# A change to a kernel

A Trainium2 kernel in Tile for eight cores. Each change is traced through the code before it is run; then its result is given, and at the end why.

## The inputs

From the reference program:

~~~python
kernel_name = 'mk_seq_postln_d1_jaxref_r4_ce4fcf'
_drawn_inputs = setup_float32
def setup_float32(seed: int=0):
    np.random.seed(seed)
    _w = jnp.asarray
    def _L0_attn_setup():
        import jax, jax.numpy as jnp
        import numpy as np
        B, N, D = (2, 512, 256)
        H, FD, HD = (16, 16, 64)
        ENC = 128
        EPS = 1e-12
        RD = 4.0
        RRD = 2.0
        R2 = float(np.sqrt(2.0))
        def taylor_exp(x):
            x2 = (x[..., :, None] * x[..., None, :]).reshape(*x.shape[:-1], FD * FD) / R2
            return jnp.concatenate([jnp.ones_like(x[..., :1]), x / RRD, x2 / RD], axis=-1)
        key = jax.random.key(0)
        ks = jax.random.split(key, 7)
        s = 1.0 / np.sqrt(D)
        x = jax.random.normal(ks[0], (B, N, D), dtype=jnp.float32)
        Wq = jax.random.normal(ks[1], (H * FD, D), dtype=jnp.float32) * s
        Wk = jax.random.normal(ks[2], (H * FD, D), dtype=jnp.float32) * s
        Wv = jax.random.normal(ks[3], (H * HD, D), dtype=jnp.float32) * s
        Wk_enc = jax.random.normal(ks[4], (H * FD, D), dtype=jnp.float32) * s
        Wv_enc = jax.random.normal(ks[5], (H * HD, D), dtype=jnp.float32) * s
        Wout = jax.random.normal(ks[6], (D, H * HD), dtype=jnp.float32) * s
        return {'x': x, 'Wq': Wq, 'Wk': Wk, 'Wv': Wv, 'Wk_enc': Wk_enc, 'Wv_enc': Wv_enc, 'Wout': Wout}
    _L0_attn_in = _L0_attn_setup()
    def _L0_ffn_setup():
        import jax, jax.numpy as jnp
        import numpy as np
        E, H, I = (8, 256, 1024)
        B, S = (4, 512)
        key = jax.random.key(0)
        k0, k1, k2, k3 = jax.random.split(key, 4)
        s = 0.02
        return {'hidden_states': jax.random.normal(k0, (B, S, H), dtype=jnp.float32), 'w1': jax.random.normal(k1, (E, H, I), dtype=jnp.float32) * s, 'b1': jnp.zeros((E, I), dtype=jnp.float32), 'w2': jax.random.normal(k2, (E, I, H), dtype=jnp.float32) * s, 'b2': jnp.zeros((E, H), dtype=jnp.float32), 'wr': jax.random.normal(k3, (H, E), dtype=jnp.float32) * s, 'br': jnp.zeros((E,), dtype=jnp.float32)}
    _L0_ffn_in = _L0_ffn_setup()
    _d = {'L0_attn_x': _L0_attn_in['x'], 'L0_attn_Wq': _L0_attn_in['Wq'], 'L0_attn_Wk': _L0_attn_in['Wk'], 'L0_attn_Wv': _L0_attn_in['Wv'], 'L0_attn_Wk_enc': _L0_attn_in['Wk_enc'], 'L0_attn_Wv_enc': _L0_attn_in['Wv_enc'], 'L0_attn_Wout': _L0_attn_in['Wout'], 'L0_ffn_w1': _L0_ffn_in['w1'], 'L0_ffn_b1': _L0_ffn_in['b1'], 'L0_ffn_w2': _L0_ffn_in['w2'], 'L0_ffn_b2': _L0_ffn_in['b2'], 'L0_ffn_wr': _L0_ffn_in['wr'], 'L0_ffn_br': _L0_ffn_in['br']}
    _x0 = _d['L0_attn_x']
    _d['L0_attn_x'] = jax.random.normal(jax.random.fold_in(jax.random.key(0), 1), (8, 512, 256), dtype=_x0.dtype)
    del _x0
    return _d
def setup_float32(seed=0):
    import zlib
    import numpy as np
    out = dict(_drawn_inputs(seed))
    spreads = {'L0_ffn_b1': (0.0, 0.409), 'L0_ffn_b2': (0.0, 0.1), 'L0_ffn_br': (0.0, 0.1)}
    factors = {}
    for name, (base, spread) in spreads.items():
        noise = np.random.default_rng([zlib.crc32(name.encode()), seed]).standard_normal(out[name].shape)
        drawn = base * np.exp(spread * noise) if base else spread * noise
        out[name] = jnp.asarray(drawn.astype(out[name].dtype))
    for name, factor in factors.items():
        out[name] = (out[name] * factor).astype(out[name].dtype)
    return out
def setup_inputs():
    return {k: jnp.asarray(v).astype(jnp.bfloat16) for k, v in setup_float32(0).items()}
~~~

## The kernel

This version passes the check below.

~~~python
from collections import deque
import concourse.bass as bass
from concourse import mybir
from concourse.masks import make_identity
from concourse.replica_groups import PhysicalAddress, get_dma_mask_from_physical, logical_to_physical_core_id
DT = mybir.dt
AF = mybir.ActivationFunctionType
ALU = mybir.AluOpType
BF = DT.bfloat16
F32 = DT.float32
AX = mybir.AxisListType
P = 128
NT = 4
D = 256
H = 16
HD = 64
E = 8
I = 1024
def input_shard_spec():
    return {"L0_attn_x": (("core_a", "core_b", "hbm"), None, None)}
def kernel(tc, ins, outs):
    nc = tc.nc
    out = outs[0]
    from contextlib import ExitStack
    with ExitStack() as st:
        cp = st.enter_context(tc.tile_pool(name="const", bufs=1))
        wk = st.enter_context(tc.tile_pool(name="work", bufs=2))
        body(tc, nc, ins, out, cp, wk)
def body(tc, nc, ins, out, cp, wk):
    ET = mybir.EngineType
    pid = nc.sync.partition_id()
    with tc.manual_schedule(engines={ET.PE}):
        with tc.tile_pool(name="psum", bufs=1, space=bass.MemoryType.PSUM) as ps:
            ctx = attention(tc, nc, ins, cp, wk, ps)
    with tc.manual_schedule(engines={ET.PE, ET.DVE, ET.Activation, ET.Pool}):
        with tc.tile_pool(name="psum2", bufs=1, space=bass.MemoryType.PSUM) as ps:
            with tc.collective(replica_groups=[list(range(8))], shared_outs=[ctx["every"][:]], sems=NT) as cc:
                mine = ffn(tc, nc, cc, cp, wk, ps, **ctx)
    write(tc, nc, pid, out, mine, ctx["every"])
def attention(tc, nc, ins, cp, wk, ps):
    V, S, G, T = nc.vector, nc.scalar, nc.gpsimd, nc.tensor
    x_d = ins["L0_attn_x"]
    g = lambda n: ins["L0_" + n][:]
    def ct(shape, dt, name):
        return cp.tile(shape, dt, name=name)
    uid = [0]
    def psS(dt=F32, shape=None):
        uid[0] += 1
        return ps.tile(shape or [P, 1024], dt, name=f"S{uid[0]}", tag="S", bufs=2)
    def psY(dt=F32, shape=None):
        uid[0] += 1
        return ps.tile(shape or [P, 512], dt, name=f"Y{uid[0]}", tag="Y", bufs=3)
    def psM(dt=F32, shape=None):
        uid[0] += 1
        return ps.tile(shape or [P, 512], dt, name=f"M{uid[0]}", tag="M", bufs=1)
    warm = ct([P, 512], BF, "warm")
    wsc = ct([P, 8], F32, "wsc")
    def keep_warm(n, w=512):
        p_ = psY()
        for _ in range(n):
            T.matmul(p_[:, 0:w], lhsT=warm[:, 0:P], rhs=warm[:, 0:w], start=True, stop=True, skip_group_check=True)
    V.memset(warm[:], 0.0)
    hm4 = ct([P, 4], F32, "hm4")
    hm = ct([P, 8], F32, "hm")
    V.memset(hm[:], 1.0)
    G.affine_select(hm[:], hm[:], pattern=[[-16, 8]], compare_op=ALU.is_ge, fill=0.0, base=0, channel_multiplier=1)
    G.affine_select(hm[:], hm[:], pattern=[[16, 8]], compare_op=ALU.is_ge, fill=0.0, base=15, channel_multiplier=-1)
    V.tensor_tensor(hm4[:], hm[:, 0:4], hm[:, 4:8], ALU.add)
    ident = ct([P, P], BF, "ident")
    make_identity(nc, ident[:])
    ones = ct([P, 512], BF, "ones")
    V.memset(ones[:], 1.0)
    tris = ct([P, P], BF, "tris")
    G.affine_select(tris[:], ones[:, 0:P], pattern=[[1, P]], compare_op=ALU.is_ge, fill=0.0, base=-1, channel_multiplier=-1)
    mhalf = ct([P, 1], F32, "mhalf")
    V.memset(mhalf[:], -0.5)
    iota_h = ct([P, 512], DT.float16, "iota_h")
    G.iota(iota_h[:], pattern=[[1, 512]], base=1, channel_multiplier=0, allow_small_or_imprecise_dtypes=True)
    iota8 = ct([P, E], DT.uint32, "iota8")
    S.activation(wsc[:], warm[:, 0:8], AF.Gelu)
    xT = ct([P, 2, 512], BF, "xT")
    wqT = ct([P, 2, D], BF, "wqT")
    wkT = ct([P, 2, D], BF, "wkT")
    wkeT = ct([P, 2, D], BF, "wkeT")
    wvT = ct([P, 2, 1024], BF, "wvT")
    wveT = ct([P, 2, 1024], BF, "wveT")
    WO = ct([P, 8, 272], BF, "WO")
    for d_, s_ in ((xT, x_d[0]), (wqT, g("attn_Wq")), (wkT, g("attn_Wk")), (wkeT, g("attn_Wk_enc")),
                   (wveT, g("attn_Wv_enc")), (wvT, g("attn_Wv")), (WO[:, :, 0:256], g("attn_Wout"))):
        nc.sync.dma_start_transpose(out=d_[:, :, :], in_=s_)
    wr = ct([P, 2, E], BF, "wr")
    nc.sync.dma_start(out=wr[:], in_=g("ffn_wr").rearrange("(t p) e -> p t e", p=P))
    br_p = ct([P, E], BF, "br_p")
    G.memset(br_p[:], 0.0)
    nc.sync.dma_start(out=br_p[0:1, :], in_=g("ffn_br").rearrange("(o e) -> o e", o=1))
    b1 = ct([P, I], BF, "b1")
    G.memset(b1[:], 0.0)
    b2 = ct([E, D], BF, "b2")
    nc.sync.dma_start(out=b1[0:E, :], in_=g("ffn_b1"))
    nc.sync.dma_start(out=b2[:], in_=g("ffn_b2"))
    wo = ct([P, 2, 1024], BF, "wo")
    nc.sync.dma_start(out=wo[:], in_=g("attn_Wout").rearrange("(t p) d -> p t d", p=P))
    w1 = [ct([P, 2, I], BF, f"w1_{e}") for e in range(E)]
    w2 = [ct([P, 8, D], BF, f"w2_{e}") for e in range(E)]
    for e in range(E):
        nc.sync.dma_start(out=w1[e][:], in_=g("ffn_w1")[e].rearrange("(k p) i -> p k i", p=P))
        nc.sync.dma_start(out=w2[e][:], in_=g("ffn_w2")[e].rearrange("(k p) d -> p k d", p=P))
    keep_warm(7)
    qf = ct([P, 2, 512], BF, "qf")
    kT = ct([P, 2, 512], BF, "kT")
    keT = ct([P, 2, P], BF, "keT")
    qm = [wk.tile([P, 4, 512], BF, name=f"qm{t}", tag="qm") for t in range(2)]
    def proj_qk(w_, t, n_):
        p_ = psY()
        for dk in range(2):
            T.matmul(p_[:, 0:n_], lhsT=w_[:, dk, t * P:(t + 1) * P], rhs=xT[:, dk, 0:n_], start=dk == 0, stop=dk == 1)
        return p_[:, 0:n_]
    def mask_q(t):
        for h in range(4):
            V.tensor_scalar(qm[t][:, h, :], qf[:, t, :], hm4[:, h:h + 1], None, ALU.mult)
    qp = [proj_qk(wqT, t, 512) for t in range(2)]
    V.tensor_copy(qf[:, 0, :], qp[0])
    S.copy(qf[:, 1, :], qp[1])
    mask_q(0)
    for t in range(2):
        S.copy(kT[:, t, :], proj_qk(wkT, t, 512))
    for t in range(2):
        S.copy(keT[:, t, :], proj_qk(wkeT, t, P))
    V.tensor_scalar(iota8[:], iota_h[:, 0:E], -1.0, None, ALU.add)
    vt = [ct([P, H, 65], BF, f"v{m}") for m in range(5)]
    for m in range(5):
        G.memset(vt[m][:, :, 64:65], 1.0)
    def v_half(m, hf):
        def f():
            p_ = psY()
            w_, tt = (wveT, 0) if m == 0 else (wvT, m - 1)
            for dk in range(2):
                T.matmul(p_[:], lhsT=xT[:, dk, tt * P:(tt + 1) * P], rhs=w_[:, dk, hf * 512:(hf + 1) * 512],
                         start=dk == 0, stop=dk == 1)
            (V.tensor_copy if hf else S.copy)(vt[m][:, 8 * hf:8 * hf + 8, 0:64], p_[:].rearrange("p (h e) -> p h e", e=64))
        return f
    every = ct([P, 8, NT, D], BF, "every")
    G.memset(every[:], 0.0)
    IW = ct([P, 2, 264], BF, "IW")
    lc = ct([P, 2, E], F32, "lc")
    G.memset(IW[:], 0.0)
    for dk in range(2):
        G.tensor_copy(IW[:, dk, dk * P:(dk + 1) * P], ident[:])
        G.tensor_copy(IW[:, dk, 256:264], wr[:, dk, :])
    b2T = ct([P, 2, E], F32, "b2T")
    b1T = ct([P, 8, E], F32, "b1T")
    def prep():
        p_ = psM()
        for k in range(8):
            for dk in range(2):
                T.matmul(p_[:, k * E:(k + 1) * E], lhsT=wo[:, dk, k * P:(k + 1) * P], rhs=wr[:, dk, :], start=dk == 0, stop=dk == 1)
        for dk in range(2):
            T.matmul(p_[:, 64:72], lhsT=ones[:, 0:P], rhs=wr[:, dk, :], start=dk == 0, stop=dk == 1)
        T.matmul(p_[:, 72:80], lhsT=ones[:, 0:P], rhs=br_p[:], start=True, stop=True)
        for m in range(8):
            T.matmul(p_[:, 128 + m * E:128 + (m + 1) * E], lhsT=b1[:, m * P:(m + 1) * P], rhs=ident[:, 0:E], start=True, stop=True)
        for m in range(2):
            T.matmul(p_[:, 192 + m * E:192 + (m + 1) * E], lhsT=b2[:, m * P:(m + 1) * P], rhs=ident[0:E, 0:E], start=True, stop=True)
        V.tensor_copy(WO[:, :, 256:264], p_[:, 0:64].rearrange("p (k e) -> p k e", e=E))
        V.tensor_copy(lc[:], p_[:, 64:80].rearrange("p (k e) -> p k e", e=E))
        V.tensor_copy(b1T[:], p_[:, 128:192].rearrange("p (k e) -> p k e", e=E))
        V.tensor_copy(b2T[:], p_[:, 192:208].rearrange("p (k e) -> p k e", e=E))
    yn = [wk.tile([P, 1024], BF, name=f"yn{j}", tag="yn", bufs=2) for j in range(NT)]
    yes = [ct([P, 2, 512], BF, f"ye{i_}") for i_ in range(2)]
    for y_ in yes:
        G.memset(y_[:], 0.0)
    x1b = ct([P, NT, D], BF, "x1b")
    oh = ct([P, NT, 2, E], BF, "oh")
    gate = ct([P, NT], F32, "gate")
    dl = ct([P, NT], F32, "dl")
    ORDER = (1, 2, 3, 0)
    fill = deque()
    Atiles, R, N = {}, {}, {}
    NA = 14
    def do_fill(budget):
        while fill and budget > 0:
            c_, f_ = fill.popleft()
            if f_ is not None:
                f_()
            budget -= c_
    def score_unit(j, t, m):
        s_ = psS()
        k_ = keT[:, t, :] if m == 0 else kT[:, t, (m - 1) * P:m * P]
        for q_ in range(2):
            rows = slice(64 * q_, 64 * q_ + 64)
            T.matmul(s_[:, q_ * 512:(q_ + 1) * 512], lhsT=k_[rows], rhs=qm[t][rows, :, j * P:(j + 1) * P],
                     start=True, stop=True)
        uid[0] += 1
        a_ = wk.tile([P, 8, P], BF, name=f"A{uid[0]}", tag="A", bufs=NA)
        S.activation(a_[:], s_[:].rearrange("p (h n) -> p h n", n=P), AF.Square, bias=1.0, scale=0.25)
        V.tensor_scalar(a_[:], a_[:], 1.0, None, ALU.add)
        if m == j + 1:
            G.affine_select(a_[:], a_[:], pattern=[[0, 8], [1, P]], compare_op=ALU.is_ge, fill=0.0, base=0, channel_multiplier=-1)
        Atiles[(j, t, m)] = a_
    def av_group(j, t, half):
        y_ = psY()
        yv = y_[:, 0:260].rearrange("p (h e) -> p h e", e=65)
        h0 = t * 8 + half * 4
        def head(i_):
            def f():
                for m in range(j + 2):
                    T.matmul(yv[:, i_, :], lhsT=Atiles[(j, t, m)][:, half * 4 + i_, :], rhs=vt[m][:, h0 + i_, :],
                             start=m == 0, stop=m == j + 1, skip_group_check=True)
            return f
        items = [(33 * (j + 2), head(i_)) for i_ in range(4)]
        def norm():
            z_ = wk.tile([P, 4], F32, name=f"z{j}_{t}_{half}", tag="z", bufs=4)
            V.tensor_scalar(z_[:], yv[:, :, 64], 2e-12, None, ALU.add)
            V.reciprocal(z_[:], z_[:])
            V.tensor_tensor(yn[j][:, h0 * 64:(h0 + 4) * 64].rearrange("p (h e) -> p h e", e=64), yv[:, :, 0:64],
                            z_[:].unsqueeze(2).broadcast_to([P, 4, 64]), ALU.mult)
        return items + [(0, norm)]
    def post(j):
        yT = wk.tile([P, 8, P], BF, name=f"yT{j}", tag="yT", bufs=2)
        st_ = wk.tile([P, 6], F32, name=f"st{j}", tag="st", bufs=2)
        mv = wk.tile([P, 2], F32, name=f"mv{j}", tag="mv", bufs=2)
        rs = wk.tile([P, 1], F32, name=f"rs{j}", tag="rs", bufs=2)
        nm = wk.tile([P, 1], F32, name=f"nm{j}", tag="nm", bufs=2)
        lg = wk.tile([P, E], F32, name=f"lg{j}", tag="lg", bufs=2)
        l2 = wk.tile([P, E], F32, name=f"l2{j}", tag="l2", bufs=2)
        mx = wk.tile([P, 8], F32, name=f"mx{j}", tag="mx", bufs=2)
        mi = wk.tile([P, 8], DT.uint32, name=f"mi{j}", tag="mi", bufs=2)
        c = {}
        def tr(t):
            def f():
                t_ = psY(BF, [P, 1024]) if j not in ORDER[-2:] else psS(BF, [P, 2048])
                for k in range(4):
                    T.transpose(t_[:, k * P:(k + 1) * P], yn[j][:, (4 * t + k) * P:(4 * t + k + 1) * P], ident[:])
                (S.copy if j in ORDER[-2:] else V.tensor_copy)(yT[:, 4 * t:4 * t + 4, :], t_[:, 0:512].rearrange("p (a b) -> p a b", b=P))
            return f
        def proj(t):
            def f():
                if t == 0:
                    c["r"] = psM() if j != ORDER[-1] else psY()
                r_ = c["r"]
                if t == 0:
                    for dk in range(2):
                        T.matmul(r_[:, 0:264], lhsT=xT[:, dk, j * P:(j + 1) * P], rhs=IW[:, dk, :], start=dk == 0, stop=False)
                for k in range(4 * t, 4 * t + 4):
                    T.matmul(r_[:, 0:264], lhsT=yT[:, k, :], rhs=WO[:, k, 0:264], start=False, stop=k == 7)
            return f
        def stats():
            r_ = c["r"]
            V.bn_stats(st_[:], r_[:, 0:256])
            V.bn_aggr(mv[:], st_[:])
            V.tensor_scalar(rs[:], mv[:, 1:2], 1e-5, None, ALU.add)
            G.tensor_tensor(rs[:], rs[:], mhalf[:], ALU.pow)
            V.tensor_scalar(l2[:], lc[:, 0, :], mv[:, 0:1], None, ALU.mult)
            V.tensor_tensor(lg[:], r_[:, 256:264], l2[:], ALU.subtract)
        def route():
            r_ = c["r"]
            V.scalar_tensor_tensor(lg[:], lg[:], rs[:, 0:1], lc[:, 1, :], ALU.mult, ALU.add)
            V.scalar_tensor_tensor(nm[:], mv[:, 0:1], -1.0, rs[:], ALU.mult, ALU.mult)
            V.max(mx[:], lg[:])
            V.max_index(mi[:], mx[:], lg[:])
            V.tensor_tensor(oh[:, j, 0, :], iota8[:], mi[:, 0:1].broadcast_to([P, E]), ALU.is_equal)
            V.tensor_tensor(oh[:, j, 1, :], iota8[:], mi[:, 0:1].broadcast_to([P, E]), ALU.is_gt)
            V.tensor_tensor(dl[:, j:j + 1], mx[:, 0:1], mx[:, 1:2], ALU.subtract)
            S.activation(x1b[:, j, :], r_[:, 0:256], AF.Identity, scale=rs[:, 0:1], bias=nm[:, 0:1])
        return [(264, tr(0)), (264, tr(1))], [(810, proj(0)), (540, proj(1))], [(0, stats), (0, route)]
    for m, hf in ((0, 0), (1, 0), (2, 0), (0, 1), (1, 1), (2, 1)):
        fill.append((530, v_half(m, hf)))
    n_unit = 0
    ready, done, later = [], [], deque()
    for j in ORDER:
        for t in range(2):
            for m in [j + 1, *range(1, j + 1), 0]:
                score_unit(j, t, m)
                if n_unit == 0:
                    mask_q(1)
                n_unit += 1
                if n_unit > 3:
                    do_fill(800)
                for group in ready:
                    fill.extend(group)
                    if later:
                        fill.extend(later.popleft())
                if ready:
                    later.extend(done)
                    done = []
                ready = []
            ready = [av_group(j, t, half) for half in range(2)]
            if (j, t) == (ORDER[0], 0):
                fill.append((950, prep))
            if j == ORDER[0]:
                for hf in range(2):
                    fill.append((530, v_half(3 + t, hf)))
        if j == ORDER[-2]:
            last2 = post(j)
        elif j != ORDER[-1]:
            done = post(j)
    for stage in later:
        fill.extend(stage)
    do_fill(1e9)
    with tc.manual_schedule(engines={mybir.EngineType.DVE, mybir.EngineType.Activation}):
        val, cnf, meta = tail(tc, nc, ct, psY, ready, last2, post(ORDER[-1]), keep_warm, ORDER, oh, ones, warm, tris)
    return dict(yes=yes, x1b=x1b, oh=oh, gate=gate, dl=dl, val=val, cnf=cnf, meta=meta, iota_h=iota_h,
                ident=ident, ones=ones, warm=warm, w1=w1, w2=w2, b1=b1, b1T=b1T, b2T=b2T, mhalf=mhalf, every=every, NA=NA)
def tail(tc, nc, ct, psY, ready, post3, post0, keep_warm, ORDER, oh, ones, warm, tris):
    V, T = nc.vector, nc.tensor
    tr3, proj3, (stats3, route3) = post3
    tr0, proj0, (stats0, route0) = post0
    run = lambda *fs: [f() for _, f in fs]
    run(*tr3)
    for group in ready:
        run(*group)
    run(*proj3, tr0[0], tr0[1], proj0[0], proj0[1], stats3, route3, stats0, route0)
    keep_warm(8)
    rk = psY()
    cn = psY()
    T.matmul(rk[:, 0:32], lhsT=ones[:, 0:P], rhs=warm[:, 0:32], start=True, stop=False, skip_group_check=True)
    for jj in range(NT):
        j = ORDER[jj]
        for k in range(jj + 1, NT):
            T.matmul(rk[:, ORDER[k] * E:(ORDER[k] + 1) * E], lhsT=ones[:, 0:P], rhs=oh[:, j, 0, :], start=False,
                     stop=False, skip_group_check=True)
        T.matmul(cn[:, 0:16], lhsT=ones[:, 0:P], rhs=oh[:, j, :, :], start=jj == 0, stop=jj == NT - 1)
        T.matmul(rk[:, j * E:(j + 1) * E], lhsT=tris[:], rhs=oh[:, j, 0, :], start=False, stop=jj == NT - 1,
                 skip_group_check=True)
    meta = ct([1, 16], DT.int32, "meta")
    cnf = ct([P, 8], F32, "cnf")
    val = ct([P, NT, E], F32, "val")
    V.tensor_scalar(meta[:, 0:8], cn[0:1, 0:8], 1.0, None, ALU.max)
    V.tensor_copy(meta[:, 8:16], cn[0:1, 8:16])
    V.scalar_tensor_tensor(val[:], rk[:, 0:32].rearrange("p (j e) -> p j e", e=E), 1.0, oh[:, :, 0, :], ALU.add, ALU.mult)
    V.tensor_copy(cnf[:], cn[:, 8:16])
    keep_warm(4)
    return val, cnf, meta
def ffn(tc, nc, cc, cp, wk, ps, yes, x1b, oh, gate, dl, val, cnf, meta, iota_h, ident, ones, warm, w1, w2, b1, b1T,
        b2T, mhalf, every, NA):
    V, S, G, T = nc.vector, nc.scalar, nc.gpsimd, nc.tensor
    uid = [0]
    def ct(shape, dt, name):
        return cp.tile(shape, dt, name=name)
    def psU(dt=F32, shape=None):
        uid[0] += 1
        return ps.tile(shape or [P, 2, 512], dt, name=f"U{uid[0]}", tag="U", bufs=2)
    def psX(dt=F32, shape=None):
        uid[0] += 1
        return ps.tile(shape or [P, 2, 512], dt, name=f"X{uid[0]}", tag="X", bufs=1)
    def psD(dt=F32, shape=None):
        uid[0] += 1
        return ps.tile(shape or [P, 512], dt, name=f"D{uid[0]}", tag="D", bufs=2)
    def counts(eng):
        key = str(eng.engine)[-4:].replace(".", "_")
        cs = [eng.alloc_register(f"cs{i_}_{key}") for i_ in range(3)]
        for r_, v_ in zip(cs, (1, 512, 2)):
            eng.reg_mov(r_, v_)
        r = [eng.alloc_register(f"cnt{i_}_{key}") for i_ in range(E)]
        eng.load(r, meta[0:1, 0:E])
        return cs, r
    def shapes(eng, cs, r, base, pair, step=None):
        one, w_, two = cs
        step = step or one
        d2 = (w_, two) if pair else (one, one)
        sh = [eng.shape_register(base + e) for e in range(E)]
        for h_ in range(2):
            eng.move_shape(sh[4 * h_:4 * h_ + 4], [[(step, r[4 * h_ + e]), d2, (one, one), (one, one)] for e in range(4)])
        return sh
    def offsets(eng):
        ro = [eng.alloc_register(f"off{i_}_{eng.engine.name}") for i_ in range(E)]
        eng.load(ro, meta[0:1, E:2 * E])
        return [eng.snap(x_, min_val=0, max_val=512) for x_ in ro]
    cs_v, r_v = counts(V)
    sh_v1 = shapes(V, cs_v, r_v, 0, False)
    cs_p, r_p = counts(T)
    sh_pe = shapes(T, cs_p, r_p, 0, False)
    zero_p = T.alloc_register("zero_p")
    T.reg_mov(zero_p, 0)
    sh_pe0 = shapes(T, cs_p, r_p, E, False, zero_p)
    cs_a, r_a = counts(S)
    sh_a = shapes(S, cs_a, r_a, 0, True)
    sh_a1 = shapes(S, cs_a, r_a, E, False)
    def at(shape, name):
        return wk.tile(shape, BF, name=name, tag="A", bufs=NA)
    xes, hts, pes = {}, {}, {}
    pt2 = [at([P, 2, 512], f"PT{s}") for s in range(2)]
    PT = [pt2[s // 2][:, s % 2] for s in range(NT)]
    ysT = ct([P, 2, 1024], BF, "ysT")
    pm2 = [at([P, 2, 512], f"Pm{j}") for j in range(2)]
    Pm = [pm2[j // 2][:, j % 2] for j in range(NT)]
    sl8 = ct([P, NT, E], F32, "sl8")
    slot = ct([P, NT], F32, "slot")
    gt = ct([P, NT], F32, "gt")
    def pbuild(e):
        pe_ = wk.tile([P, NT, 512], BF, name=f"pe{e}", tag="pe", bufs=2)
        for j in range(NT):
            V.tensor_scalar(pe_[:, j, :].shape_from_register(sh_v1[e]), iota_h[:].shape_from_register(sh_v1[e]),
                            val[:, j, e:e + 1], None, ALU.is_equal)
        pes[e] = pe_
    def disp(e):
        s_ = psX()
        xes[e] = xe = wk.tile([P, 2, 512], BF, name=f"xe{e}", tag="xe", bufs=2)
        def mm(k, j):
            return lambda: T.matmul(s_[:, k, :].shape_from_register(sh_pe[e]), lhsT=x1b[:, j, k * P:(k + 1) * P],
                                    rhs=pes[e][:, j, :].shape_from_register(sh_pe[e]), start=j == 0, stop=j == NT - 1)
        def evac():
            V.tensor_copy(xe[:].shape_from_register(sh_v2[e]), s_[:].shape_from_register(sh_v2[e]))
        return [mm(k, j) for k in range(2) for j in range(NT)], evac
    def up(e, mp):
        if mp == 0:
            hts[e] = wk.tile([P, 8, 512], BF, name=f"ht{e}", tag="big", bufs=2)
        paired = mp % 2 == (e == E - 1)
        u_ = psU()
        mms = []
        for i_ in range(2):
            m = 2 * mp + i_
            o_ = u_[:, i_, :].shape_from_register(sh_pe[e])
            if paired:
                mms.append(lambda o_=o_, m=m: T.matmul(
                    o_, lhsT=b1[:, m * P:(m + 1) * P], rhs=ident[:, e:e + 1].broadcast_to([P, 512]).shape_from_register(sh_pe0[e]),
                    start=True, stop=False))
            for k in range(2):
                mms.append(lambda o_=o_, m=m, k=k: T.matmul(
                    o_, lhsT=w1[e][:, k, m * P:(m + 1) * P], rhs=xes[e][:, k, :].shape_from_register(sh_pe[e]),
                    start=not paired and k == 0, stop=k == 1))
        def gelu():
            if not paired:
                for i_ in range(2):
                    m = 2 * mp + i_
                    S.activation(hts[e][:, m, :].shape_from_register(sh_a1[e]), u_[:, i_, :].shape_from_register(sh_a1[e]), AF.Gelu,
                                 bias=b1T[:, m, e:e + 1])
                return
            S.activation(hts[e][:, 2 * mp:2 * mp + 2, :].shape_from_register(sh_a[e]), u_[:].shape_from_register(sh_a[e]), AF.Gelu)
        return mms, gelu
    def down(e):
        ye = yes[e % 2]
        halves = []
        for m2 in range(2):
            def half(m2=m2):
                p_ = psD()
                o_ = p_[:].shape_from_register(sh_pe[e])
                mms = [lambda k=k: T.matmul(o_, lhsT=w2[e][:, k, m2 * P:(m2 + 1) * P],
                                            rhs=hts[e][:, k, :].shape_from_register(sh_pe[e]), start=k == 0, stop=k == 7)
                       for k in range(8)]
                def evac():
                    V.tensor_scalar(ye[:, m2, :].shape_from_register(sh_v1[e]), p_[:].shape_from_register(sh_v1[e]),
                                    b2T[:, m2, e:e + 1], None, ALU.add)
                    if e >= E - 3:
                        V.tensor_copy(ysT[:, m2, bass.ds(o_dve[e], 512)], ye[:, m2, :])
                    elif m2:
                        G.tensor_copy(ysT[:, :, bass.ds(o_pool[e], 512)], ye[:])
                return mms, evac
            halves.append(half)
        return halves
    def slots():
        V.tensor_tensor(sl8[:], oh[:, :, 0, :], cnf[:].unsqueeze(1).broadcast_to([P, NT, E]), ALU.mult)
        V.tensor_tensor(sl8[:], sl8[:], val[:], ALU.add)
        V.tensor_reduce(slot[:], sl8[:], AX.X, ALU.add)
        V.tensor_scalar(gate[:], gt[:], 0.5, 0.5, ALU.mult, ALU.add)
    def pm_build(j):
        (G if j < 2 else V).tensor_scalar(Pm[j], iota_h[:], slot[:, j:j + 1], gate[:, j:j + 1], ALU.is_equal, ALU.mult)
    def pt_build(s):
        t_ = psX(BF, [P, 2048])
        for j in range(NT):
            T.transpose(t_[:, j * P:(j + 1) * P], Pm[j][:, s * P:(s + 1) * P], ident[:])
        V.tensor_copy(PT[s], t_[:, 0:512])
    S.activation(gt[:], dl[:], AF.Tanh, scale=0.5)
    pbuild(0)
    sh_v2 = shapes(V, cs_v, r_v, E, True)
    mms, evac = disp(0)
    for f in mms:
        f()
    pbuild(1)
    evac()
    o_pool = offsets(G)
    o_dve = offsets(V)
    for e in range(E):
        dn = down(e - 1) if e else []
        dmm, devac = disp(e + 1) if e + 1 < E else ([], None)
        for mp in range(4):
            umm, gelu = up(e, mp)
            for f in umm:
                f()
            gelu()
            if mp < 2:
                for f in dmm[4 * mp:4 * mp + 4]:
                    f()
            if dn:
                if mp % 2 == 0:
                    dq, yevac = dn[mp // 2]()
                for f in dq[4 * (mp % 2):4 * (mp % 2) + 4]:
                    f()
            if mp == 0 and e + 2 < E:
                pbuild(e + 2)
            if mp == 1:
                if devac:
                    devac()
                if e == 0:
                    slots()
                if dn:
                    yevac()
            if mp == 2 and 3 <= e <= 6:
                pt_build(e - 3)
            if mp == 3 and dn:
                yevac()
        if e in (0, 1):
            pm_build(e)
        if e in (1, 2):
            pm_build(e + 1)
    S.activation(gt[:, 0:1], gt[:, 0:1], AF.Sqrt)
    pst = [psU()[:, 0, 0:256], psU()[:, 0, 0:256], psX()[:, 0, 0:256]]
    for half in down(E - 1):
        mms, evac = half()
        for f in mms:
            f()
        evac()
    for j in range(NT - 1):
        T.matmul(pst[j], lhsT=ident[:], rhs=x1b[:, j, :], start=True, stop=False)
    ys = at([P, NT, D], "ys")
    ts_ = [psD(BF, [P, 1024]) for _ in range(2)]
    for dk in range(2):
        for s in range(NT):
            T.transpose(ts_[s // 2][:, (s % 2) * 256 + dk * P:(s % 2) * 256 + (dk + 1) * P], ysT[:, dk, s * P:(s + 1) * P], ident[:])
    for h_ in range(2):
        (V.tensor_copy if h_ == 0 else S.copy)(ys[:, 2 * h_:2 * h_ + 2, :], ts_[h_][:, 0:512].rearrange("p (s d) -> p s d", d=D))
    mine = [at([P, D], f"mine{j}") for j in range(NT)]
    pst.append(psD()[:, 0:256])
    for j in range(NT):
        for s in range(NT):
            T.matmul(pst[j], lhsT=PT[s][:, j * P:(j + 1) * P], rhs=ys[:, s, :], start=j == NT - 1 and s == 0, stop=s == NT - 1 and j < NT - 1)
    T.matmul(pst[NT - 1], lhsT=ident[:], rhs=x1b[:, NT - 1, :], start=False, stop=True)
    st_ = ct([P, NT, 6], F32, "st2")
    mv = ct([P, NT, 2], F32, "mv2")
    rs = ct([P, NT], F32, "rs2")
    nm = ct([P, NT], F32, "nm2")
    eps = ct([P, 1], F32, "eps")
    V.memset(eps[:], 1e-5)
    def stats(j):
        V.bn_stats(st_[:, j, :], pst[j])
        V.bn_aggr(mv[:, j, :], st_[:, j, :])
        S.activation(rs[:, j:j + 1], mv[:, j, 1:2], AF.Sqrt, bias=eps[:])
    def norm(j):
        V.reciprocal(rs[:, j:j + 1], rs[:, j:j + 1])
        if j == 0:
            V.tensor_scalar(mine[j][:], pst[j], mv[:, j, 0:1], rs[:, j:j + 1], ALU.subtract, ALU.mult)
        else:
            V.scalar_tensor_tensor(nm[:, j:j + 1], mv[:, j, 0:1], -1.0, rs[:, j:j + 1], ALU.mult, ALU.mult)
    def norm_act(j):
        S.activation(mine[j][:], pst[j], AF.Identity, scale=rs[:, j:j + 1], bias=nm[:, j:j + 1])
    stats(0)
    stats(1)
    norm(0)
    stats(2)
    norm(1)
    norm_act(1)
    stats(3)
    norm(2)
    norm_act(2)
    norm(3)
    norm_act(3)
    send(tc, cc, mine, every)
    return mine
def send(tc, cc, mine, every):
    def engines(src, dst):
        mask = get_dma_mask_from_physical(src, dst)
        return mask, bin(mask).count("1")
    for arm in tc.SwitchCoreId([mybir.EngineType.Pool]):
        rank = arm.logical % 8
        base = arm.logical - rank
        phys = [logical_to_physical_core_id(base + r, arm.node_id_4) for r in range(8)]
        root = PhysicalAddress.from_phys(phys[0], node_id=arm.node_id_4)
        if not rank:
            cc.wait_entry_barrier(synchronizes=[])
        for j in range(NT):
            if rank:
                cc.remote_dma(every[:, rank, j, :], mine[j][:], remote_sem=cc.sems[j], pid=root.pnc,
                              routing_id=root.rid, dma_engine_mask=engines(phys[rank], phys[0])[0])
            else:
                cc.wait_inc(cc.sems[j], sum(engines(phys[r], phys[0])[1] for r in range(1, 8)),
                            acquire=[every[:, 1:8, j, :]])
def write(tc, nc, pid, out, mine, every):
    with tc.If(pid == 0):
        for j in range(NT):
            nc.sync.dma_start(out=out[0, j * P:(j + 1) * P, :], in_=mine[j][:])
        for j in range(NT):
            nc.sync.dma_start(out=out[1:8, j * P:(j + 1) * P, :].rearrange("r p d -> p r d"), in_=every[:, 1:8, j, :])
~~~

## The check

Each version is built for the chip and then run in the instruction-level simulator with its race detector on. The run must end, and the outputs must be finite and agree with the reference within bounds. A version can fail by a data race, a semaphore race, a deadlock, NaN or inf, wrong values, a read of memory that it has not written, or a refusal by the build. The simulator fills memory that was never written with NaN and refuses most reads of bytes that still belong to an earlier tile. Tile gives a tile its slot at its first write; tiles of one tag take their slots in the order in which the code first writes them, while other ready work may be reordered; a deadlock over slots is found when the kernel is built.

## Change 1, to the kernel above

~~~diff
--- before.py
+++ after.py
@@ -77,7 +77,9 @@
     iota_h = ct([P, 512], DT.float16, "iota_h")
     G.iota(iota_h[:], pattern=[[1, 512]], base=1, channel_multiplier=0, allow_small_or_imprecise_dtypes=True)
     iota8 = ct([P, E], DT.uint32, "iota8")
-    S.activation(wsc[:], warm[:, 0:8], AF.Gelu)
+    eps = ct([P, 1], F32, "eps1")
+    V.memset(eps[:], 1e-5)
+    S.activation(wsc[:], warm[:, 0:8], AF.Sqrt)
     xT = ct([P, 2, 512], BF, "xT")
     wqT = ct([P, 2, D], BF, "wqT")
     wkT = ct([P, 2, D], BF, "wkT")
@@ -137,7 +139,7 @@
             for dk in range(2):
                 T.matmul(p_[:], lhsT=xT[:, dk, tt * P:(tt + 1) * P], rhs=w_[:, dk, hf * 512:(hf + 1) * 512],
                          start=dk == 0, stop=dk == 1)
-            (V.tensor_copy if hf else S.copy)(vt[m][:, 8 * hf:8 * hf + 8, 0:64], p_[:].rearrange("p (h e) -> p h e", e=64))
+            V.tensor_copy(vt[m][:, 8 * hf:8 * hf + 8, 0:64], p_[:].rearrange("p (h e) -> p h e", e=64))
         return f
     every = ct([P, 8, NT, D], BF, "every")
     G.memset(every[:], 0.0)
@@ -173,7 +175,7 @@
     oh = ct([P, NT, 2, E], BF, "oh")
     gate = ct([P, NT], F32, "gate")
     dl = ct([P, NT], F32, "dl")
-    ORDER = (1, 2, 3, 0)
+    ORDER = (0, 1, 2, 3)
     fill = deque()
     Atiles, R, N = {}, {}, {}
     NA = 14
@@ -193,28 +195,41 @@
         uid[0] += 1
         a_ = wk.tile([P, 8, P], BF, name=f"A{uid[0]}", tag="A", bufs=NA)
         S.activation(a_[:], s_[:].rearrange("p (h n) -> p h n", n=P), AF.Square, bias=1.0, scale=0.25)
-        V.tensor_scalar(a_[:], a_[:], 1.0, None, ALU.add)
+        if m:
+            V.tensor_scalar(a_[:], a_[:], 1.0, None, ALU.add)
         if m == j + 1:
             G.affine_select(a_[:], a_[:], pattern=[[0, 8], [1, P]], compare_op=ALU.is_ge, fill=0.0, base=0, channel_multiplier=-1)
         Atiles[(j, t, m)] = a_
-    def av_group(j, t, half):
+    def av_start(j, t, half):
         y_ = psY()
+        h0 = t * 8 + half * 4
+        T.matmul(y_[:, 0:260], lhsT=ones[:, 0:P], rhs=vt[0][:, h0:h0 + 4, :], start=True, stop=False, skip_group_check=True)
+        return y_
+    def av_block(y_, j, t, half, m, last):
+        for i_ in range(4):
+            T.matmul(y_[:, i_ * 65:(i_ + 1) * 65], lhsT=Atiles[(j, t, m)][:, half * 4 + i_, :],
+                     rhs=vt[m][:, t * 8 + half * 4 + i_, :], start=False, stop=last, skip_group_check=True)
+    def norm(y_, j, t, half):
         yv = y_[:, 0:260].rearrange("p (h e) -> p h e", e=65)
         h0 = t * 8 + half * 4
-        def head(i_):
-            def f():
-                for m in range(j + 2):
-                    T.matmul(yv[:, i_, :], lhsT=Atiles[(j, t, m)][:, half * 4 + i_, :], rhs=vt[m][:, h0 + i_, :],
-                             start=m == 0, stop=m == j + 1, skip_group_check=True)
-            return f
-        items = [(33 * (j + 2), head(i_)) for i_ in range(4)]
-        def norm():
-            z_ = wk.tile([P, 4], F32, name=f"z{j}_{t}_{half}", tag="z", bufs=4)
-            V.tensor_scalar(z_[:], yv[:, :, 64], 2e-12, None, ALU.add)
-            V.reciprocal(z_[:], z_[:])
-            V.tensor_tensor(yn[j][:, h0 * 64:(h0 + 4) * 64].rearrange("p (h e) -> p h e", e=64), yv[:, :, 0:64],
-                            z_[:].unsqueeze(2).broadcast_to([P, 4, 64]), ALU.mult)
-        return items + [(0, norm)]
+        z_ = wk.tile([P, 4], F32, name=f"z{j}_{t}_{half}", tag="z", bufs=4)
+        return [lambda: V.tensor_scalar(z_[:], yv[:, :, 64], 2e-12, None, ALU.add),
+                lambda: V.reciprocal(z_[:], z_[:]),
+                lambda: V.tensor_tensor(yn[j][:, h0 * 64:(h0 + 4) * 64].rearrange("p (h e) -> p h e", e=64), yv[:, :, 0:64],
+                                        z_[:].unsqueeze(2).broadcast_to([P, 4, 64]), ALU.mult)]
+    def av_group(j, t, half):
+        c = {}
+        def start():
+            c["y"] = av_start(j, t, half)
+        def block(m, last):
+            return lambda: av_block(c["y"], j, t, half, m, last)
+        def norms():
+            for f in norm(c["y"], j, t, half):
+                f()
+        ms = unit_order(j)
+        return [(133, start)] + [(132, block(m, m == ms[-1])) for m in ms] + [(0, norms)]
+    def unit_order(j):
+        return [j + 1, *range(1, j + 1), 0]
     def post(j):
         yT = wk.tile([P, 8, P], BF, name=f"yT{j}", tag="yT", bufs=2)
         st_ = wk.tile([P, 6], F32, name=f"st{j}", tag="st", bufs=2)
@@ -226,32 +241,32 @@
         mx = wk.tile([P, 8], F32, name=f"mx{j}", tag="mx", bufs=2)
         mi = wk.tile([P, 8], DT.uint32, name=f"mi{j}", tag="mi", bufs=2)
         c = {}
-        def tr(t):
+        def tr(k0, n, eng):
             def f():
-                t_ = psY(BF, [P, 1024]) if j not in ORDER[-2:] else psS(BF, [P, 2048])
-                for k in range(4):
-                    T.transpose(t_[:, k * P:(k + 1) * P], yn[j][:, (4 * t + k) * P:(4 * t + k + 1) * P], ident[:])
-                (S.copy if j in ORDER[-2:] else V.tensor_copy)(yT[:, 4 * t:4 * t + 4, :], t_[:, 0:512].rearrange("p (a b) -> p a b", b=P))
+                t_ = psY(BF, [P, 1024])
+                for k in range(n):
+                    T.transpose(t_[:, k * P:(k + 1) * P], yn[j][:, (k0 + k) * P:(k0 + k + 1) * P], ident[:])
+                eng(yT[:, k0:k0 + n, :], t_[:, 0:n * P].rearrange("p (a b) -> p a b", b=P))
             return f
-        def proj(t):
+        def proj(k0, n):
             def f():
-                if t == 0:
-                    c["r"] = psM() if j != ORDER[-1] else psY()
+                if k0 == 0:
+                    c["r"] = psM()
                 r_ = c["r"]
-                if t == 0:
+                if k0 == 0:
                     for dk in range(2):
                         T.matmul(r_[:, 0:264], lhsT=xT[:, dk, j * P:(j + 1) * P], rhs=IW[:, dk, :], start=dk == 0, stop=False)
-                for k in range(4 * t, 4 * t + 4):
+                for k in range(k0, k0 + n):
                     T.matmul(r_[:, 0:264], lhsT=yT[:, k, :], rhs=WO[:, k, 0:264], start=False, stop=k == 7)
             return f
         def stats():
             r_ = c["r"]
             V.bn_stats(st_[:], r_[:, 0:256])
             V.bn_aggr(mv[:], st_[:])
-            V.tensor_scalar(rs[:], mv[:, 1:2], 1e-5, None, ALU.add)
-            G.tensor_tensor(rs[:], rs[:], mhalf[:], ALU.pow)
+            S.activation(rs[:], mv[:, 1:2], AF.Sqrt, bias=eps[:])
             V.tensor_scalar(l2[:], lc[:, 0, :], mv[:, 0:1], None, ALU.mult)
             V.tensor_tensor(lg[:], r_[:, 256:264], l2[:], ALU.subtract)
+            V.reciprocal(rs[:], rs[:])
         def route():
             r_ = c["r"]
             V.scalar_tensor_tensor(lg[:], lg[:], rs[:, 0:1], lc[:, 1, :], ALU.mult, ALU.add)
@@ -262,54 +277,72 @@
             V.tensor_tensor(oh[:, j, 1, :], iota8[:], mi[:, 0:1].broadcast_to([P, E]), ALU.is_gt)
             V.tensor_tensor(dl[:, j:j + 1], mx[:, 0:1], mx[:, 1:2], ALU.subtract)
             S.activation(x1b[:, j, :], r_[:, 0:256], AF.Identity, scale=rs[:, 0:1], bias=nm[:, 0:1])
-        return [(264, tr(0)), (264, tr(1))], [(810, proj(0)), (540, proj(1))], [(0, stats), (0, route)]
-    for m, hf in ((0, 0), (1, 0), (2, 0), (0, 1), (1, 1), (2, 1)):
-        fill.append((530, v_half(m, hf)))
+        return tr, proj, stats, route
+    def v_fill(m):
+        return [[(530, v_half(m, hf))] for hf in range(2)]
+    LAST = ORDER[-1]
+    posts = {j: post(j) for j in ORDER}
     n_unit = 0
-    ready, done, later = [], [], deque()
+    fill.extend([(530, v_half(0, 0)), (530, v_half(1, 0)), (530, v_half(0, 1)), (530, v_half(1, 1))])
+    ready, later = [], deque()
     for j in ORDER:
+        tr, proj, stats, route = posts[j]
         for t in range(2):
-            for m in [j + 1, *range(1, j + 1), 0]:
+            ms = unit_order(j)
+            for i_, m in enumerate(ms):
                 score_unit(j, t, m)
                 if n_unit == 0:
                     mask_q(1)
                 n_unit += 1
                 if n_unit > 3:
-                    do_fill(800)
+                    do_fill(750)
+                if (j, t) == (LAST, 1):
+                    if i_ == 1:
+                        do_fill(1e9)
+                        ys_ = [av_start(j, t, half) for half in range(2)]
+                    if i_ >= 1:
+                        for half in range(2):
+                            av_block(ys_[half], j, t, half, ms[i_ - 1], False)
                 for group in ready:
                     fill.extend(group)
                     if later:
                         fill.extend(later.popleft())
                 if ready:
-                    later.extend(done)
-                    done = []
+                    while later:
+                        fill.extend(later.popleft())
                 ready = []
-            ready = [av_group(j, t, half) for half in range(2)]
+            if (j, t) != (LAST, 1):
+                ready = [av_group(j, t, half) for half in range(2)]
+                ready.append([(264, tr(4 * t, 4, V.tensor_copy))])
+                if j == LAST:
+                    ready.append([(810, proj(0, 4))])
+                elif t == 1:
+                    ready.append([(810, proj(0, 4)), (540, proj(4, 4))])
+                if t == 1:
+                    ready.append([(0, stats), (0, route)])
             if (j, t) == (ORDER[0], 0):
-                fill.append((950, prep))
-            if j == ORDER[0]:
-                for hf in range(2):
-                    fill.append((530, v_half(3 + t, hf)))
-        if j == ORDER[-2]:
-            last2 = post(j)
-        elif j != ORDER[-1]:
-            done = post(j)
-    for stage in later:
-        fill.extend(stage)
-    do_fill(1e9)
+                ready.append([(950, prep)])
+            if j < NT - 1:
+                later.append([(530, v_half(j + 2, t))])
     with tc.manual_schedule(engines={mybir.EngineType.DVE, mybir.EngineType.Activation}):
-        val, cnf, meta = tail(tc, nc, ct, psY, ready, last2, post(ORDER[-1]), keep_warm, ORDER, oh, ones, warm, tris)
+        for half in range(2):
+            av_block(ys_[half], LAST, 1, half, ms[-1], True)
+        for f in zip(*(norm(ys_[half], LAST, 1, half) for half in range(2))):
+            for g_ in f:
+                g_()
+        tr, proj, stats, route = posts[LAST]
+        tr(4, 2, S.copy)()
+        tr(6, 2, V.tensor_copy)()
+        proj(4, 2)()
+        proj(6, 2)()
+        stats()
+        route()
+        S.activation(wsc[:], warm[:, 0:8], AF.Gelu)
+        val, cnf, meta = counting(tc, nc, ct, psY, keep_warm, ORDER, oh, ones, warm, tris)
     return dict(yes=yes, x1b=x1b, oh=oh, gate=gate, dl=dl, val=val, cnf=cnf, meta=meta, iota_h=iota_h,
                 ident=ident, ones=ones, warm=warm, w1=w1, w2=w2, b1=b1, b1T=b1T, b2T=b2T, mhalf=mhalf, every=every, NA=NA)
-def tail(tc, nc, ct, psY, ready, post3, post0, keep_warm, ORDER, oh, ones, warm, tris):
+def counting(tc, nc, ct, psY, keep_warm, ORDER, oh, ones, warm, tris):
     V, T = nc.vector, nc.tensor
-    tr3, proj3, (stats3, route3) = post3
-    tr0, proj0, (stats0, route0) = post0
-    run = lambda *fs: [f() for _, f in fs]
-    run(*tr3)
-    for group in ready:
-        run(*group)
-    run(*proj3, tr0[0], tr0[1], proj0[0], proj0[1], stats3, route3, stats0, route0)
     keep_warm(8)
     rk = psY()
     cn = psY()
~~~

### Trace

1. Hunks in order.
   - Setup: adds const tile `eps1` [P,1] F32 with a memset; the warm activation on `wsc` becomes Sqrt.
   - `v_half`: every evacuation goes to V.
   - `ORDER` becomes (0,1,2,3).
   - `score_unit`: the +1 on `a_` is skipped when m is 0. `av_start`, `av_block`, `norm` and `unit_order` replace the per-head loops (tags Y, z, A; `vt`, `yn`).
   - `post`: `tr(k0,n,eng)` uses tag Y, `proj(k0,n)` uses tag M, and `rs` comes from Sqrt plus reciprocal.
   - Driver: new `fill`, `ready` and `later` ordering, with the last half-tile unrolled.
   - `tail` is cut to `counting`; Gelu on `wsc` comes late.

2. Names. `counting(tc, nc, ct, psY, keep_warm, ORDER, oh, ones, warm, tris)` matches its call. `posts`, `LAST` and `ys_` are set before use, `ys_` at i_ = 1 of (3,1). The closures take `half`, `m`, `last`, `k0` and `n` as arguments, so nothing binds late. `eps1` has a name distinct from the later "eps". Its memset is traced before any `stats`.

3. Does dropping +1 for m = 0 lose a term? The weight was 1 + (1+s/4)^2. `av_start` runs `lhsT=ones[:, 0:P], rhs=vt[0][:, h0:h0+4, :]`, which adds the sum over the 128 encoder keys of 1·v to every query row. Column 64 of `vt[0]` is 1.0, so the denominator gains 128. Block m = 0 adds the squares. It is never the diagonal block, since m == j+1 is at least 1, so no mask is missed. The term is restored.

4. PSUM flags. `av_start` has start=True over 0:260 (1040 bytes, one bank), clearing the bank's bits and then setting those columns. All later `av_block` matmuls have start=False and land in 65-column parts of 0:260, so they add, as the Trainium skill's PSUM page describes for has_written. Only one `first_mm` falls in that bank per group. The output is [P,260] against an rhs of [P,4,65]. That is 260 elements on both sides, below 512, and the same form as `cn[:, 0:16]` with `rhs=oh[:, j, :, :]`.

5. Is every `vt` part written before it is read? Fill begins v00, v10, v01, v11 (m, half).
   - Unit 3 (0,1,m=1) flushes av(0,0,0), v20, av(0,0,1), tr, prep.
   - Unit 4 pops v00 and v10; unit 5 pops v01 and v11, then flushes av(0,1,0), v21, av(0,1,1), tr, two proj, stats, route.
   - Unit 6 pops av(0,0,0) at 397, its norm and v20. Unit 7 pops av(0,0,1), tr and prep.
   - Middle: unit 10 starts av(1,0,0), which needs `vt[2]` heads 0-3, from v20 at unit 6. av(1,1,·) at units 13-14 needs v21, popped at unit 8.
   - v30 goes at unit 11 and v31 at 13, before av(2,0) at 16. v40 goes at 17.
   - v41 is flushed at unit 19 and popped at unit 20, before the (3,1) blocks from unit 25.

   Every producer precedes its reader in the FIFO.

6. Does `proj` read `WO[:, :, 256:264]` before prep? Prep is popped at unit 7 and proj(0,4) of j = 0 at unit 9. Closed.

7. A slots: could the score queue stall PE? There are 28 units (4, 6, 8, 10) and NA = 14. A cycle needs a reader of unit n to sit in PE order behind the score of about unit n+16. Units 5-7 are read at 10-12, 8-10 at 13-14, 15-18 at 20-21. Units 19-23 are read at 25 by `do_fill(1e9)`, with seven tiles live. The lag stays under ten, so there is no cycle.

8. Last half-tile. `ms` = [4,1,2,3,0]. At i_ = 1, fill is emptied, two Y tiles are opened and block m = 4 is issued. At i_ = 2, 3, 4 blocks 1, 2, 3 follow, and after the loop block 0 with last=True. Each A tile is made before its block, and none is used twice for one half.

9. Y slots, three in all. `ys_` holds two. `tr(4,2)` can take the third; `tr(6,2)` needs one released by the final norm multiplies, which stand earlier on DVE and depend only on finished PE work. `keep_warm`, `rk` and `cn` then reuse slots whose copies are already issued. In the manual ACT order copy, Sqrt, Identity, Gelu, nothing waits on a later entry. No deadlock follows. The banks are S 4, Y 3, M 1, which is 8.

10. M, one slot. Prep, then r0, r1, r2, r3. r3 opens in `proj(0,4)` inside `do_fill(1e9)`; route of j = 2 is earlier in the FIFO (unit 23) and has no dependence on later PE work. r3 then stays open over the `ys_` blocks, which are in other banks. `proj(4,2)` and `proj(6,2)` cover k = 4..7 with stop at 7. `yT[3]` is fully written: 0-3, 4-5, 6-7.

11. Reused work tiles. All posts are created up front, but slots come at first write, in order j = 0,1,2,3. `yn[2]` is first written at unit 17, after the last transposes of `yn[0]` at unit 9. `yn[3]` follows the transposes of `yn[1]` at 14. `z_` has four buffers and at most two are needed together in the tail.

12. `stats`: rs = Sqrt(var + 1e-5), then `V.reciprocal(rs[:], rs[:])`, then `route` reads it. The value is positive and finite, and equals the old power of -0.5 within the small Sqrt error. ACT reads SBUF `mv` and an SBUF bias, both legal. In `l2` and `lg` nothing uses `rs` before the reciprocal. Cross-engine waits are generated from the tiles.

13. `ORDER` in the ranks: `rk` adds counts of earlier j to later ones through `ORDER[k]`, and `stop` and `start` go by jj. The slot permutation changes consistently in `val`, so both dispatch and combine see it.

14. SBUF, in bytes per partition, small tiles taken as 32. Const: weights w1 and w2 65536, `every` 16384, `vt` 10400, the rest 45280, together 137600 with `eps1`. Work: A 28672, big 16384, qm 8192, pe 8192, yn 4096, yT 4096, xe 4096, small 640, together 74368. The sum is 211968 against about 208 KiB, and growth is 32 bytes. It fits.

15. `wsc` is written twice on ACT and never read. Sqrt of 0 is 0. The ffn, send and write parts are untouched, so the remote semaphores keep their counts.

16. Weighing. No fault was found. The riskiest new access is the ones matmul standing in for the dropped +1; `start=True` on `y_[:, 0:260]` followed by `start=False` blocks closes it. A remaining small doubt is a top-1 choice flipped by altered rounding, though A for m = 0 is now rounded without the extra 1. The forecast is a pass.

Verdict before the run: it passes the check (chance of passing: 88 in 100).

### Result

The version passed the check.

## Why change 1 passed

A near version deadlocked:

~~~text
concourse.bass_interp.DeadlockException: Deadlock detected!
Tile M33_416 (needed by I-417, InstMatmult from kernel.py::158) is waiting for a slot of tag 'M' of pool 'psum' (bufs=1); all of that tag's slots are held by M30_402.
If the tiles on a line above must be live at the same time, raise bufs= for their tag or give some of them another tag.
Core 0, ins I-418, InstMatmult from kernel.py::158 deadlocked waiting for instruction I-417, InstMatmult from kernel.py::158 to start in instruction I-418
Core 0, ins I-419, InstMatmult from kernel.py::158 deadlocked waiting for instruction I-418, InstMatmult from kernel.py::158 to start in instruction I-419
[cut]
~~~

From that version to this one:

~~~diff
--- before.py
+++ after.py
@@ -315,6 +315,8 @@
                 ready = [av_group(j, t, half) for half in range(2)]
                 ready.append([(264, tr(4 * t, 4, V.tensor_copy))])
-                if t == 0 or j != LAST:
-                    ready.append([(810 if t == 0 else 540, proj(4 * t, 4))])
+                if j == LAST:
+                    ready.append([(810, proj(0, 4))])
+                elif t == 1:
+                    ready.append([(810, proj(0, 4)), (540, proj(4, 4))])
                 if t == 1:
                     ready.append([(0, stats), (0, route)])
~~~

Tag `M` has `bufs=1`, and PE runs in manual order. The slot is shared by `prep`, through `p_ = psM()`, and by each residual tile, through `c["r"] = psM()`, which stays open from `proj(0, 4)` until `route` has read it. These lifetimes must not interleave.

The queue order keeps them apart. After (0,0) `ready` holds two AV groups, one `tr` and then `prep`; no `proj` is there. Both projections of j = 0 come with `elif t == 1`, together and before `stats` and `route`. `prep` is popped at unit 7, `proj(0, 4)` of j = 0 at unit 9, and `proj(4, 4)`, `stats` and `route` at unit 10.

The near version appended `proj(0, 4)` at t = 0, ahead of `prep`. M30_402, by this order the residual tile of j = 0, took the slot. M33_416, `prep`'s tile, then waited. What would free M30 includes `proj(4, 4)`, queued behind `prep` on PE, so the wait was a cycle. The message names the tag and both tiles; that M30 is j = 0's residual is read from the code. The rule, one slot per live tile of a tag, comes from the message.

That order would also have read `WO[:, k, 0:264]` before `prep` writes columns 256:264 (not run, as the deadlock came first).

On a chip. No chip run of this version is shown, and a pass in the simulator leaves that open.

The trace in hindsight. The forecast was right. Step 10 decided it, with the order "Prep, then r0, r1, r2, r3", resting on the unit schedule of steps 5 and 6 (prep at unit 7, `proj(0,4)` at 9).

Recounted: 28 units, seven A tiles live at unit 25, eight PSUM banks, and 211968 bytes of SBUF.

Step 16 named the ones matmul as the riskiest access; the near version's run shows that the order on the single M slot was at least as delicate. The pass settles the deadlock questions over A, Y and M, and shows that no flipped top-1 choice took the outputs out of bounds in the simulator. No step rested on left-out lines.

To carry over. When fill work is reordered on a manually scheduled engine and tiles share a tag with `bufs=1`, list every tile of that tag in queue order and check that the last reader of each, and the work that reader needs, comes before the next tile's first write.
